# A change to a kernel

A Trainium2 kernel in raw Bass. Each change is traced through the code before it is run; then its result is given, and at the end why.

## The inputs

From the reference program:

~~~python
kernel_name = 'mk_seq_preln_d1_jaxref_r4_4b2a0f'
~~~

The reference program's inputs, by name, type and shape:

~~~text
L0_attn_x: float32 [8, 512, 256]
L0_attn_Wq: float32 [256, 256]
L0_attn_bq: float32 [256]
L0_attn_Wk: float32 [256, 16]
L0_attn_bk: float32 [16]
L0_attn_Wv: float32 [256, 16]
L0_attn_bv: float32 [16]
L0_attn_Wo: float32 [256, 256]
L0_attn_bo: float32 [256]
L0_ffn_W1: float32 [8, 256, 1024]
L0_ffn_b1: float32 [8, 1024]
L0_ffn_W2: float32 [8, 1024, 256]
L0_ffn_b2: float32 [8, 256]
L0_ffn_Wr: float32 [256, 8]
L0_ffn_br: float32 [8]
~~~

## The kernel

This version passes the check below. Parts that the changes do not touch are left out, as marked.

~~~python
from contextlib import ExitStack
import numpy as np
import concourse.bass as bass
from concourse import mybir
F32 = mybir.dt.float32
F32R = mybir.dt.float32r
BF16 = mybir.dt.bfloat16
I32 = mybir.dt.int32
ALU = mybir.AluOpType
ACT = mybir.ActivationFunctionType
AX = mybir.AxisListType
P = 128
B, T, D = 8, 512, 256
H, HD = 16, 16
QT = T // P
KD = D // P
NT = B * QT
N = B * T
E, F = 8, 1024
KF = F // P
EPS = 1e-5
QSCALE = HD ** -0.5
PAIRS = H // 2
GROUPS = H // 4
BIG = -1e38
S_BANKS = 4 + 8 + 16 + 16
HALF_BANKS = S_BANKS // 2
T_BANKS = 10
MAX_BLOCKS = (2 * N + E * (P - 1)) // P
LIST_ROWS = E * (N // P) + 1
PAD = 2 * N
WE = KD * F + KF * D
NBIAS = E * KF + KD + 1
EARLY = 1
PREP = 15
ROUTE = 32
R_SCORES, R_MASKS, R_DIFF, R_RANK = 1, 20, 21, 25
TABLE, ROWS_AT, IDS_AT = 24, 12, 17
C_ID, C_MA, C_MB, C_REV, C_BASE, C_CNT, C_BLK, C_COL, C_IDS = (
    0, 128, 129, 130, 138, 146, 178, 178 + MAX_BLOCKS, 179 + MAX_BLOCKS)
C_END = C_IDS + 2 * QT
CB_ID, CB_S, CB_T, CB_U, CB_ONE, CB_END = 0, 128, 256, 384, 512, 640
def constants():
    row = np.arange(P)
    c = np.zeros((P, C_END), np.float32)
    c[:, C_ID:C_ID + P] = np.eye(P)
    c[:96, C_MA] = (row[:96] % 32) < 16
    c[:96, C_MB] = (row[:96] % 32) >= 16
    c[96:100, C_MA] = [1, 0, 1, 0]
    c[96:100, C_MB] = [0, 1, 0, 1]
    c[:, C_REV:C_REV + E] = E - np.arange(E)
    c[:, C_BASE:C_BASE + E] = N * np.arange(E)
    c[:, C_CNT:C_CNT + N // P] = P * np.arange(N // P)
    c[:, C_BLK:C_BLK + MAX_BLOCKS] = np.arange(MAX_BLOCKS)
    c[:, C_COL] = row
    c[:, C_IDS:C_END] = row[:, None] + (N * np.arange(2)[:, None] + P * np.arange(QT) - T).reshape(1, -1)
    b = np.zeros((P, CB_END), np.float32)
    b[:, CB_ID:CB_ID + P] = np.eye(P)
    b[:, CB_S:CB_S + P] = np.where(row[None, :] > row[:, None], BIG, 0)
    b[:, CB_T:CB_T + P] = np.where(row[:, None] > row[None, :], BIG, 0)
    b[:, CB_U:CB_U + P] = row[:, None] < row[None, :]
    b[:, CB_ONE:CB_ONE + P] = 1
    half = HD // 2
    theta = np.float32(10000.0) ** (-np.arange(half, dtype=np.float32) / np.float32(half))
    freqs = np.arange(T, dtype=np.float32)[:, None] * theta[None, :].astype(np.float32)
    cos, sin = np.cos(freqs).astype(np.float32).T, np.sin(freqs).astype(np.float32).T
    rope = np.zeros((P, 2, T), np.float32)
    for r in range(P):
        d = r % HD
        if d < half:
            rope[r, 0] = cos[d]
            rope[r, 1] = -sin[d] if d < half // 2 else sin[d]
        else:
            rope[r, 0] = 1
    return c, b, rope
def rotation():
    q = HD // 4
    return [i + q if i % HD < q else i - q if i % HD < 2 * q else i for i in range(32)]
def layer(nc, x, Wq, bq, Wk, bk, Wv, bv, Wo, bo, W1, b1, W2, b2, Wr, br, const, constb, rope, out):
    xn2_dram = nc.dram_tensor("xn2_rows", (N, D), F32, kind="Internal").ap()
    list_dram = nc.dram_tensor("expert_lists", (LIST_ROWS * P, 1), I32, kind="Internal").ap()
    y_dram = nc.dram_tensor("expert_rows", (2 * N, D), F32, kind="Internal").ap()
    with ExitStack() as ctx:
        def sem(name):
            return ctx.enter_context(nc.semaphore(name))
        def sb(name, shape, dt=F32, stack=ctx):
            return stack.enter_context(nc.sbuf_tensor(name, shape, dt))
        S = [ctx.enter_context(nc.psum_tensor(f"S{i}", [P, 512], F32)) for i in range(3)]
        TT = [ctx.enter_context(nc.psum_tensor(f"T{i}", [P, 512], F32)) for i in range(2)]
        PV = ctx.enter_context(nc.psum_tensor("PV", [P, 512], F32))
        M = [ctx.enter_context(nc.psum_tensor(f"M{i}", [P, 512], F32)) for i in range(2)]
        Y = [PV, S[2]]
        cst = sb("cst", [P, C_END])
        cstb = sb("cstb", [P, CB_END], BF16)
        ident = cst[:, C_ID:C_ID + P]
        identb = cstb[:, CB_ID:CB_ID + P]
        xres = sb("xres", [P, NT, D])
        gate = sb("gate", [P, 2, NT])
        biasT = sb("biasT", [P, NBIAS])
        blk_expert = sb("blk_expert", [P, MAX_BLOCKS], I32)
        slots = sb("slots", [P, MAX_BLOCKS], I32)
        slot_tok = sb("slot_tok", [P, MAX_BLOCKS], I32)
        b2b = sb("b2b", [P, E, D])
        ffn = ExitStack()
        W = sb("W", [P, E, WE], F32, ffn)
# ... lines 106 to 117 left out
        wkv = sb("wkv", [P, KD, P])
        wo = sb("wo", [P, KD, D])
        wr = sb("wr", [P, KD, E])
        bob = sb("bob", [P, D])
        brb = sb("brb", [P, E])
        brow = sb("brow", [NBIAS, P])
        padrows = sb("padrows", [P, LIST_ROWS], I32)
        minus_half = sb("minus_half", [P, QT])
        ones = sb("ones", [P, T])
        st = [sb(f"st{i}", [P, QT, 6]) for i in range(2)]
        mv = [sb(f"mv{i}", [P, QT, 2]) for i in range(2)]
        veps = [sb(f"veps{i}", [P, QT]) for i in range(2)]
        rstd = [sb(f"rstd{i}", [P, QT]) for i in range(2)]
        xh = [sb(f"xh{i}", [P, QT, D]) for i in range(2)]
        xT = [sb(f"xT{i}", [P, KD, T]) for i in range(2)]
        qraw = sb("qraw", [P, 3, T])
        qrot = sb("qrot", [P, 3, T])
        qhi = sb("qhi", [P, 2, T], F32R)
        qlo = sb("qlo", [P, 2, T], F32R)
        khl = sb("khl", [P, T], F32R)
        KK = [[sb(f"K{p}{s}", [P, T], F32R) for s in range(2)] for p in range(2)]
        QQ = [sb(f"Q{p}", [P, PAIRS, T], F32R) for p in range(2)]
        Va = [sb(f"V{p}", [P, QT, 32]) for p in range(2)]
        nmax = sb("nmax", [P, QT, H])
        nsplit = sb("nsplit", [P, QT, 2 * H], F32R)
        mT = sb("mT", [2 * H, T], F32R)
        prob = sb("prob", [P, T_BANKS, 512])
        oT = sb("oT", [P, GROUPS, T])
        rden = sb("rden", [P, QT, H])
        on = sb("on", [P, QT, D])
        oT2 = sb("oT2", [P, KD, T])
        sc = sb("sc", [P, QT, E])
        tmp = sb("tmp", [P, QT, E])
        oh = sb("oh", [P, 2, QT, E])
        top = sb("top", [P, 2, QT])
        first = sb("first", [P, QT])
        gex = sb("gex", [P, QT])
        gsum = sb("gsum", [P, QT])
        maskb = sb("maskb", [P, QT, E], BF16)
        cum = sb("cum", [P, QT + 1, E])
        cumb = sb("cumb", [P, QT, E], BF16)
        rank = sb("rank", [P, QT, E])
        posf = sb("posf", [P, 2, QT])
# ... lines 161 to 168 left out
        zeros8 = sb("zeros8", [P, E])
        le = sb("le", [P, MAX_BLOCKS, E])
        lec = sb("lec", [P, E])
        lecn = sb("lecn", [P, E])
        colv = sb("colv", [P, 4])
        rowi = sb("rowi", [P, 1], I32)
        ids_r = sb("ids_r", [MAX_BLOCKS, P], I32)
        ids_f = sb("ids_f", [MAX_BLOCKS, P])
        sl_f = sb("sl_f", [P, MAX_BLOCKS])
        sl_g = sb("sl_g", [P, MAX_BLOCKS])
        blk_f = sb("blk_f", [P, MAX_BLOCKS])
        x_in = [sem(f"x_in{i}") for i in range(2)]
        setup_in = sem("setup_in")
        list_init = sem("list_init")
        weights_in = [sem(f"weights_in{e}") for e in range(E)]
        weights_ready = sem("weights_ready")
        prep = sem("prep")
        bias_row = sem("bias_row")
        stats = [sem("stats_ln1"), sem("stats_ln2")]
        aggr = [sem("aggr_ln1"), sem("aggr_ln2")]
        eps_in = [sem("eps_ln1"), sem("eps_ln2")]
        rstd_s = [sem("rstd_ln1"), sem("rstd_ln2")]
        xh_s = [sem("xh_ln1"), sem("xh_ln2")]
        xt_full = [sem("xt_full_ln1"), sem("xt_full_ln2")]
        xt_sb = [sem("xt_sb_ln1"), sem("xt_sb_ln2")]
        bo_added = sem("bo_added")
        qkv_full = sem("qkv_full")
        qkv_sb = sem("qkv_sb")
        shuffled = sem("shuffled")
        cos_mul = sem("cos_mul")
        sin_mul = sem("sin_mul")
        roped = sem("roped")
        hi_s = sem("hi_s")
        klo_s = sem("klo_s")
        ka_s = sem("ka_s")
        split_s = sem("split_s")
        stack_in = [sem("stack_in0"), sem("stack_in1")]
        s_full = sem("s_full")
        s_max = sem("s_max")
        nsplit_s = sem("nsplit_s")
        mt_full = sem("mt_full")
        mt_sb = sem("mt_sb")
        m_in = sem("m_in")
        t_full = sem("t_full")
        exps = sem("exps")
        v_full = sem("v_full")
        v_sb = sem("v_sb")
        pv_full = sem("pv_full")
        ot_sb = sem("ot_sb")
        otr_full = sem("otr_full")
        rden_s = sem("rden_s")
        on_s = sem("on_s")
        ott_full = sem("ott_full")
        ott_sb = sem("ott_sb")
        wo_full = sem("wo_full")
        x2_s = sem("x2_s")
        xn2_out = sem("xn2_out")
# ... lines 226 to 253 left out
        NSETUP = 20
        S_SLOTS = 27
        def steps(eng, prologue, step, last):
            prologue()
            step(0, 0, True, False, True)
            with eng.Fori(0, 2) as j:
                step(2 * j + 1, 1, True, True, True)
                step(2 * j + 2, 0, True, True, True)
            step(5, 1, True, True, True)
            step(6, 0, True, True, False)
            step(7, 1, False, True, False)
            last()
        def half_banks(t):
            for qt, nh in ((0, 4), (1, 2), (2, 1), (3, 1)):
                for h in range(8 * t, 8 * t + 8, nh):
                    yield qt, h, nh
        PARTS = ((0, 1), (2, 0), (1, 1))
        BANKS = [*half_banks(0), *half_banks(1)]
        def banks_of(g, k):
            if g == 0:
                return range(0)
            at = T_BANKS * (g - 1) + k
            return range(min(S_BANKS, S_BANKS * at // S_SLOTS), min(S_BANKS, S_BANKS * (at + 1) // S_SLOTS))
        def blocks(eng, body):
            body(0, 0, True)
            body(1, 1, True)
            with eng.Fori(1, (MAX_BLOCKS - 1) // 2) as j:
                body(2 * j, 0, True)
                body(2 * j + 1, 1, True)
            body(MAX_BLOCKS - 1, 0, False)
        def settle(eng, at):
            if not isinstance(at, int):
                eng.sem_inc(settled, 1)
        assert MAX_BLOCKS % 2 == 1 and S_BANKS % 2 == 0
        block = ctx.enter_context(nc.Block())
        @block.sync
        def _(sp):
            def load(dst, src):
                sp.dma_start(dst, src).then_inc(setup_in, 16)
            for b in range(B):
                if b == 2:
                    load(cst[:, :], const)
                    load(prob[:, 0:2, :].rearrange("p a n -> p (a n)")[:, 0:CB_END], constb)
                    load(wq[:, :, :], Wq.rearrange("(k p) n -> p k n", p=P))
# ... lines 298 to 310 left out
                if b >= 2:
                    sp.wait_ge(x_in[b % 2], 16 * (b // 2))
                sp.dma_start(xres[:, QT * b:QT * b + QT, :],
                             x[b].rearrange("(i p) d -> p i d", p=P)).then_inc(x_in[b % 2], 16)
            sp.wait_ge(prep, 1)
            sp.dma_start(list_dram.rearrange("(p n) a -> p (n a)", p=P), padrows[:, :]).then_inc(list_init, 16)
            def weights(e):
                sp.dma_start(W[:, e, 0:KD * F].rearrange("p (k n) -> p k n", k=KD),
                             W1[e].rearrange("(k p) n -> p k n", p=P)).then_inc(weights_in[e], 16)
                sp.dma_start(W[:, e, KD * F:WE].rearrange("p (k n) -> p k n", k=KF),
                             W2[e].rearrange("(k p) n -> p k n", p=P)).then_inc(weights_in[e], 16)
            def stack(b, par, t):
                sp.wait_ge(split_s, 3 * b + (1 if t == 0 else 3))
                for g in range(4):
                    pair = 4 * t + g
                    for part, src in ((0, qhi), (1, qhi), (2, qlo)):
                        sp.dma_start(QQ[par][32 * part:32 * part + 32, pair, :].bitcast(F32),
                                     src[32 * g:32 * g + 32, t, :].bitcast(F32)).then_inc(stack_in[t], 16)
            def prologue():
                stack(0, 0, 0)
                stack(0, 0, 1)
                maxima_in(0, 0)
                for e in range(EARLY):
                    weights(e)
                sp.dma_start(b2b[:, :, :], b2.partition_broadcast(P)).then_inc(weights_in[0], 16)
            def maxima_in(b, par):
                sp.wait_ge(mt_sb, b + 1)
                for part in range(2):
                    for one in range(2):
                        at = H * part + one
                        sp.dma_start(QQ[par][96 + 2 * part + one:97 + 2 * part + one, :, :].bitcast(F32),
                                     mT[at:at + H - 1:2, :].bitcast(F32)).then_inc(m_in, 16)
            def step(s, par, a, d, _):
                if a:
                    stack(s + 1, 1 - par, 0)
                    stack(s + 1, 1 - par, 1)
                if d:
                    store(s - 1)
                if a:
                    maxima_in(s + 1, 1 - par)
            def store(b):
                sp.wait_ge(xh_s[1], QT * b + QT)
                sp.dma_start(xn2_dram[bass.ds(T * b, T), :].rearrange("(i p) d -> p i d", p=P),
                             xh[1][:, :, :]).then_inc(xn2_out, 16)
            steps(sp, prologue, step, lambda: store(B - 1))
            sp.wait_ge(table, TABLE)
            sp.wait_ge(xn2_out, 16 * B)
            for e in range(EARLY, E):
                weights(e)
            for e in range(E):
                sp.wait_ge(weights_in[e], 48 if e == 0 else 32)
                sp.sem_inc(weights_ready, 1)
            for i in range(2):
                sp.wait_ge(scat[i], 16 * ((MAX_BLOCKS + 1 - i) // 2))
            sp.wait_ge(f2_full, MAX_BLOCKS)
            yv = y_dram.rearrange("(c i p) d -> p c i d", p=P, c=2)
            for b in range(B):
                for c in range(2):
                    sp.dma_start(W[:, b // 2, 2048 * (b % 2) + 1024 * c:2048 * (b % 2) + 1024 * (c + 1)]
                                 .rearrange("p (i d) -> p i d", d=D),
                                 yv[:, c, QT * b:QT * b + QT, :]).then_inc(y_in[b], 16)
            for b in range(B):
                sp.wait_ge(sum_s, QT * b + QT)
                sp.dma_start(out[b].rearrange("(i p) d -> p i d", p=P),
                             xres[:, QT * b:QT * b + QT, :]).then_inc(out_done, 16)
            sp.wait_ge(out_done, 16 * B)
        @block.gpsimd
        def _(pool):
            def rsqrt(n, b):
                pool.wait_ge(eps_in[n], b + 1)
                pool.tensor_tensor(rstd[n][:, :], veps[n][:, :], minus_half[:, :], ALU.pow).then_inc(rstd_s[n], 1)
            def rope_one(b, i, t, rows):
                pool.wait_ge(shuffled, 3 * b + i + 1)
                raw = qraw[0:rows, t, :]
                pool.tensor_tensor(raw, raw, ropes[0:rows, 0, :], ALU.mult).then_inc(cos_mul, 1)
            def rope_all(b):
                rope_one(b, 0, 0, P)
                rope_one(b, 1, 2, 96)
                rope_one(b, 2, 1, P)
            def add_bo(b):
                pool.wait_ge(xh_s[0], QT * b + QT)
                xb = xres[:, bass.ds(QT * b, QT), :]
                pool.tensor_tensor(xb, xb, bob[:, :].unsqueeze(1).broadcast_to([P, QT, D]),
                                   ALU.add).then_inc(bo_added, 1)
            def scatter_ids(b):
                pool.wait_ge(route, ROUTE * b + ROUTE)
                settle(pool, b)
                for c in range(2):
                    for i in range(QT):
                        pool.indirect_dma_start(
                            out=list_dram[:, :], out_offset=bass.IndirectOffsetOnAxis(ap=pos[:, c, i:i + 1], axis=0),
                            in_=idi[:, c, i:i + 1], in_offset=None).then_inc(listed, 16)
            def prologue():
                pool.wait_ge(prep, 2)
                rsqrt(0, 0)
                pool.wait_ge(setup_in, 16 * NSETUP)
                rsqrt(0, 1)
                rope_all(0)
                add_bo(0)
                pool.wait_ge(list_init, 16)
            def step(s, par, a, d, ln):
                if a:
                    rope_all(s + 1)
                    add_bo(s + 1)
                if d:
                    rsqrt(1, s - 1)
                if ln:
                    rsqrt(0, s + 2)
                if d:
                    scatter_ids(s - 1)
            def last():
                rsqrt(1, B - 1)
                scatter_ids(B - 1)
            steps(pool, prologue, step, last)
            pool.wait_ge(table, ROWS_AT)
            pool.wait_ge(listed, 16 * 2 * QT * B)
            pool.indirect_dma_start(
                out=ids_r[:, :], out_offset=None, in_=list_dram.rearrange("(r n) a -> r (n a)", n=P),
                in_offset=bass.IndirectOffsetOnAxis(ap=rowi[0:MAX_BLOCKS, 0:1], axis=0)).then_inc(rows_in, 16)
            pool.wait_ge(table, TABLE)
            pool.wait_ge(xn2_out, 16 * B)
            def gather(t, par, again):
                if again:
                    pool.wait_ge(gath[par], 8 * (t - par))
                    pool.wait_ge(xgt_full, t - 1)
                pool.tensor_copy(tok_now[par][:, :], slot_tok[:, bass.ds(t, 1)]).then_inc(now_s, 1)
                pool.wait_ge(now_s, t + 1)
                settle(pool, t)
                pool.indirect_dma_start(
                    out=xg[par][:, :], out_offset=None, in_=xn2_dram[:, :],
                    in_offset=bass.IndirectOffsetOnAxis(ap=tok_now[par][:, 0:1], axis=0)).then_inc(gath[par], 16)
            def scatter(t, par, again):
                if again:
                    pool.wait_ge(scat[par], 8 * (t - par))
                pool.tensor_copy(slot_now[par][:, :], slots[:, bass.ds(t, 1)]).then_inc(snow_s, 1)
                pool.wait_ge(y_s, t + 1)
                pool.wait_ge(snow_s, t + 1)
                settle(pool, t)
                pool.indirect_dma_start(
                    out=y_dram[:, :], out_offset=bass.IndirectOffsetOnAxis(ap=slot_now[par][:, 0:1], axis=0),
                    in_=yrow[par][:, :], in_offset=None, bounds_check=2 * N - 1,
                    oob_is_err=False).then_inc(scat[par], 16)
            for t in range(2):
                gather(t, t, False)
            for t in range(2):
                gather(t + 2, t, True)
                scatter(t, t, False)
            with pool.Fori(1, (MAX_BLOCKS - 3) // 2) as j:
                for par in range(2):
                    gather(2 * j + par + 2, par, True)
                    scatter(2 * j + par, par, True)
            gather(MAX_BLOCKS - 1, 0, True)
            for t in range(MAX_BLOCKS - 3, MAX_BLOCKS):
                scatter(t, t % 2, True)
        @block.scalar
        def _(act):
            def evac_xT(n, b, k):
                act.wait_ge(xt_full[n], KD * b + k + 1)
                if n == 0 and not (isinstance(b, int) and b == 0):
                    act.wait_ge(qkv_full, 3 * b)
                if n == 1 and not (isinstance(b, int) and b == 0):
                    act.wait_ge(sc_full, b)
                act.activation(xT[n][:, k, :], M[1 - k if n == 0 else k][:, :], ACT.Copy).then_inc(xt_sb[n], 1)
            def evac_qkv(b, i):
                t, bank = PARTS[i]
                act.wait_ge(qkv_full, 3 * b + i + 1)
                if not (isinstance(b, int) and b == 0):
                    act.wait_ge(split_s, 3 * b)
                    act.wait_ge(v_full, 2 * b)
                bias = biasT[:, E * KF + t:E * KF + t + 1]
                act.activation(qraw[:, t, :], M[bank][:, :], ACT.Identity, bias=bias,
                               scale=1.0 if t == 2 else QSCALE).then_inc(qkv_sb, 1)
            def evac_v(b, par):
                for u in range(2):
                    act.wait_ge(v_full, 2 * b + u + 1)
                    if not (isinstance(b, int) and b < 2):
                        act.wait_ge(pv_full, 3 * GROUPS * (b - 1))
                    act.activation(Va[par][:, 2 * u:2 * u + 2, 0:HD],
                                   M[u][:, 0:64].rearrange("p (i w) -> p i w", w=32)[:, :, 0:HD],
                                   ACT.Copy).then_inc(v_sb, 1)
            def exp_bank(s, g, k):
                stage = 0 if k < 4 else 1 if k < 8 else 2
                act.wait_ge(t_full, GROUPS * T_BANKS * s + T_BANKS * g + k + 1)
                if not (isinstance(s, int) and s == 0 and g == 0):
                    act.wait_ge(pv_full, 3 * GROUPS * s + 3 * g + stage - 2)
                act.activation(prob[:, k, :], TT[k % 2][:, :], ACT.Exp).then_inc(exps, 1)
            def evac_oT(s, g):
                act.wait_ge(pv_full, 3 * GROUPS * s + 3 * g + 3)
                if not (isinstance(s, int) and s == 0):
                    act.wait_ge(otr_full, QT * s)
                act.activation(oT[:, g, :], PV[:, :], ACT.Copy).then_inc(ot_sb, 1)
            def evac_oTT(b, k):
                act.wait_ge(ott_full, KD * b + k + 1)
                if not (isinstance(b, int) and b == 0):
                    act.wait_ge(wo_full, 2 * b)
                act.activation(oT2[:, k, :], M[k][:, :], ACT.Copy).then_inc(ott_sb, 1)
            def gate_exp(b):
                act.wait_ge(route, ROUTE * b + R_DIFF)
                act.activation(gex[:, :], gex[:, :], ACT.Exp).then_inc(gexp, 1)
            def prologue():
                act.wait_ge(prep, PREP)
                for k in range(KD):
                    evac_xT(0, 0, k)
                for i in range(3):
                    evac_qkv(0, i)
                evac_v(0, 0)
                evac_mT(0)
            def evac_mT(b):
                act.wait_ge(mt_full, b + 1)
                if not (isinstance(b, int) and b == 0):
                    act.wait_ge(m_in, 64 * b)
                act.activation(mT[:, :], M[0][0:2 * H, :], ACT.Copy).then_inc(mt_sb, 1)
# ... lines 523 to 546 left out
            def last():
                for k in range(KD):
                    evac_oTT(B - 1, k)
                for k in range(KD):
                    evac_xT(1, B - 1, k)
                gate_exp(B - 1)
            steps(act, prologue, step, last)
            def evac_xgT(t, par):
                act.wait_ge(xgt_full, t + 1)
                if not (isinstance(t, int) and t < 2):
                    act.wait_ge(f1_full, 2 * t - 2)
                act.activation(xgT[par][:, :, :], M[0][:, 0:D].rearrange("p (k n) -> p k n", k=KD),
                               ACT.Copy).then_inc(xgt_sb, 1)
            def evac_h1(t):
                act.wait_ge(f1_full, 2 * t + 2)
                if not (isinstance(t, int) and t == 0):
                    act.wait_ge(htr_full, 2 * t)
                act.activation(hs[:, 512:1024], S[1][:, :], ACT.Copy).then_inc(hs1, 1)
# ... lines 565 to 567 left out
            def body(t, par, following):
                if following:
                    evac_xgT(t + 1, 1 - par)
                for c in range(2):
                    act.wait_ge(z_s, 2 * t + c + 1)
                    half = hT[:, 4 * c:4 * c + 4, :]
                    act.activation(half, half, ACT.Gelu_apprx_tanh).then_inc(gelu_s, 1)
                if following:
                    evac_h1(t + 1)
            blocks(act, body)
        @block.vector
        def _(dve):
            def tile_of(b, i):
                return xres[:, bass.ds(QT * b + i, 1), :].rearrange("p a d -> p (a d)")
            def ln_stats(n, b, par):
# ... lines 583 to 594 left out
                dve.wait_ge(aggr[n], QT * b + QT)
                dve.tensor_scalar(veps[n][:, :], mv[n][:, :, 1], EPS, None, ALU.add).then_inc(eps_in[n], 1)
            def ln_apply(n, b):
                dve.wait_ge(rstd_s[n], b + 1)
                if not (isinstance(b, int) and b == 0):
                    dve.wait_ge(xt_full[n], KD * b)
                    if n == 1:
                        dve.wait_ge(xn2_out, 16 * b)
                for i in range(QT):
                    dve.tensor_scalar(xh[n][:, i, :], tile_of(b, i),
                                      mv[n][:, i, 0:1], rstd[n][:, i:i + 1], ALU.subtract, ALU.mult)\
                       .then_inc(xh_s[n], 1)
            def shuffle_one(b, i, t):
                dve.wait_ge(qkv_sb, 3 * b + i + 1)
                settle(dve, b)
                dve.stream_shuffle(qrot[:, t, :], qraw[:, t, :], ROT).then_inc(shuffled, 1)
            def sin_one(b, i, t, rows):
                dve.wait_ge(shuffled, 3 * b + i + 1)
                rot = qrot[0:rows, t, :]
                dve.tensor_tensor(rot, rot, ropes[0:rows, 1, :], ALU.mult).then_inc(sin_mul, 1)
            def add_one(b, i, t, rows):
                dve.wait_ge(cos_mul, 3 * b + i + 1)
                dve.wait_ge(sin_mul, 3 * b + i + 1)
                dve.tensor_tensor(qraw[0:rows, t, :], qraw[0:rows, t, :], qrot[0:rows, t, :],
                                  ALU.add).then_inc(roped, 1)
# ... lines 620 to 628 left out
                shuffle_one(b, 2, 1)
                sin_one(b, 2, 1, P)
                add_one(b, 2, 1, P)
                split_q(b, 2, 1)
            def split_q(b, i, t):
                dve.wait_ge(roped, 3 * b + i + 1)
                if not (isinstance(b, int) and b == 0):
                    dve.wait_ge(stack_in[t], 16 * 12 * b)
                dve.tensor_copy(qhi[:, t, :], qraw[:, t, :]).then_inc(hi_s, 1)
                dve.wait_ge(hi_s, 3 * b + i + 1)
                dve.tensor_tensor(qlo[:, t, :], qraw[:, t, :], qhi[:, t, :].bitcast(F32),
                                  ALU.subtract).then_inc(split_s, 1)
            def split_k(b, par):
                dve.wait_ge(roped, 3 * b + 2)
                dve.tensor_copy(khl[0:96, :], qraw[0:96, 2, :]).then_inc(hi_s, 1)
                dve.wait_ge(hi_s, 3 * b + 2)
                dve.tensor_tensor(khl[32:64, :], qraw[32:64, 2, :], khl[32:64, :].bitcast(F32),
                                  ALU.subtract).then_inc(klo_s, 1)
                dve.wait_ge(klo_s, b + 1)
                if not (isinstance(b, int) and b < 2):
                    dve.wait_ge(t_full, GROUPS * T_BANKS * (b - 1))
                dve.tensor_scalar(KK[par][0][:, :], khl[:, :].bitcast(F32), cst[:, C_MA:C_MA + 1], None,
                                  ALU.mult).then_inc(ka_s, 1)
                dve.tensor_scalar(KK[par][1][:, :], khl[:, :].bitcast(F32), cst[:, C_MB:C_MB + 1], None,
                                  ALU.mult).then_inc(split_s, 1)
            def maxima(b, n):
                qt, h, nh = BANKS[n]
                w = P * (qt + 1)
                dve.wait_ge(s_full, S_BANKS * b + n + 1)
                dve.tensor_reduce(nmax[:, qt, h:h + nh], S[n % 3][:, 0:nh * w].rearrange("p (h w) -> p h w", h=nh),
                                  AX.X, ALU.max, negate=True).then_inc(s_max, 1)
            def split_maxima(b):
                dve.wait_ge(s_max, S_BANKS * b + S_BANKS)
                if not (isinstance(b, int) and b == 0):
                    dve.wait_ge(mt_full, b)
                dve.tensor_copy(nsplit[:, :, 0:H], nmax[:, :, :]).then_inc(nsplit_s, 1)
                dve.wait_ge(nsplit_s, 2 * b + 1)
                dve.tensor_tensor(nsplit[:, :, H:2 * H], nmax[:, :, :], nsplit[:, :, 0:H].bitcast(F32),
                                  ALU.subtract).then_inc(nsplit_s, 1)
            def normalise(b, i):
                bank = M[i % 2][:, :].rearrange("p (h w) -> p h w", w=32)
                dve.wait_ge(otr_full, QT * b + i + 1)
                dve.reciprocal(rden[:, i, :], bank[:, :, HD]).then_inc(rden_s, 1)
                dve.wait_ge(rden_s, QT * b + i + 1)
                if not (isinstance(b, int) and b == 0):
                    dve.wait_ge(ott_full, KD * b)
                dve.tensor_tensor(on[:, i, :].rearrange("p (h d) -> p h d", d=HD), bank[:, :, 0:HD],
                                  rden[:, i, :].unsqueeze(2).broadcast_to([P, H, HD]), ALU.mult).then_inc(on_s, 1)
            def residual(b, u):
                dve.wait_ge(wo_full, 2 * b + u + 1)
                dve.wait_ge(bo_added, b + 1)
                two = xres[:, bass.ds(QT * b + 2 * u, 2), :]
                dve.tensor_tensor(two, M[u][:, :].rearrange("p (i d) -> p i d", i=2), two, ALU.add)\
                   .then_inc(x2_s, 1)
            def over_experts(ap):
                return ap.unsqueeze(2).broadcast_to([P, QT, E])
            def over_tiles(at):
                return cst[:, at:at + E].unsqueeze(1).broadcast_to([P, QT, E])
            def after(b, n):
                dve.wait_ge(route, ROUTE * b + n)
            def route_first(b):
                dve.wait_ge(sc_full, b + 1)
                dve.tensor_tensor(sc[:, :, :], M[0][:, 0:QT * E].rearrange("p (i e) -> p i e", e=E),
                                  brb[:, :].unsqueeze(1).broadcast_to([P, QT, E]), ALU.add).then_inc(route, 1)
                after(b, 1)
                dve.tensor_reduce(top[:, 0, :], sc[:, :, :], AX.X, ALU.max).then_inc(route, 1)
                after(b, 2)
                dve.tensor_tensor(tmp[:, :, :], sc[:, :, :], over_experts(top[:, 0, :]), ALU.is_equal).then_inc(route, 1)
                after(b, 3)
                dve.tensor_tensor(tmp[:, :, :], tmp[:, :, :], over_tiles(C_REV), ALU.mult).then_inc(route, 1)
            def route_first_end(b):
                after(b, 4)
                dve.tensor_reduce(first[:, :], tmp[:, :, :], AX.X, ALU.max).then_inc(route, 1)
                after(b, 5)
                dve.tensor_tensor(oh[:, 0, :, :], tmp[:, :, :], over_experts(first[:, :]), ALU.is_equal)\
                   .then_inc(route, 1)
            def route_second(b):
                after(b, 6)
                dve.scalar_tensor_tensor(out=tmp[:, :, :], in0=oh[:, 0, :, :], scalar=-3e38, in1=sc[:, :, :],
                                         op0=ALU.mult, op1=ALU.add).then_inc(route, 1)
                after(b, 7)
                dve.tensor_reduce(top[:, 1, :], tmp[:, :, :], AX.X, ALU.max).then_inc(route, 1)
                after(b, 8)
                dve.tensor_tensor(tmp[:, :, :], tmp[:, :, :], over_experts(top[:, 1, :]), ALU.is_equal).then_inc(route, 1)
                after(b, 9)
                dve.tensor_tensor(tmp[:, :, :], tmp[:, :, :], over_tiles(C_REV), ALU.mult).then_inc(route, 1)
            def route_second_end(b):
                after(b, 10)
                dve.tensor_reduce(first[:, :], tmp[:, :, :], AX.X, ALU.max).then_inc(route, 1)
                after(b, 11)
                dve.tensor_tensor(oh[:, 1, :, :], tmp[:, :, :], over_experts(first[:, :]), ALU.is_equal)\
                   .then_inc(route, 1)
                after(b, 12)
                dve.tensor_tensor(tmp[:, :, :], oh[:, 0, :, :], oh[:, 1, :, :], ALU.add).then_inc(route, 1)
# ... lines 723 to 738 left out
            def route_gates(b):
                dve.wait_ge(gexp, b + 1)
                dve.tensor_scalar(gsum[:, :], gex[:, :], 1.0, None, ALU.add).then_inc(route, 1)
                after(b, 22)
                dve.reciprocal(gate[:, 0, bass.ds(QT * b, QT)], gsum[:, :]).then_inc(route, 1)
                after(b, 23)
                dve.tensor_tensor(gate[:, 1, bass.ds(QT * b, QT)], gex[:, :], gate[:, 0, bass.ds(QT * b, QT)],
                                  ALU.mult).then_inc(route, 1)
            def route_places(b):
                dve.wait_ge(rank_full, b + 1)
                dve.tensor_tensor(rank[:, :, :], M[1][:, 0:QT * E].rearrange("p (i e) -> p i e", e=E),
                                  over_tiles(C_BASE), ALU.add).then_inc(route, 1)
                for c in range(2):
                    after(b, 25 + 2 * c)
                    dve.tensor_tensor(tmp[:, :, :], oh[:, c, :, :], rank[:, :, :], ALU.mult).then_inc(route, 1)
                    after(b, 26 + 2 * c)
                    dve.tensor_reduce(posf[:, c, :], tmp[:, :, :], AX.X, ALU.add).then_inc(route, 1)
# ... lines 756 to 758 left out
                dve.tensor_copy(pos[:, :, :], posf[:, :, :]).then_inc(route, 1)
                dve.tensor_scalar(idf[:, :, :], idf[:, :, :], float(T), None, ALU.add).then_inc(route, 1)
                after(b, 31)
                dve.tensor_copy(idi[:, :, :], idf[:, :, :]).then_inc(route, 1)
            def prologue():
                dve.memset(padrows[:, :], PAD).then_inc(prep, 1)
                dve.memset(minus_half[:, :], -0.5).then_inc(prep, 1)
                dve.memset(ones[:, :], 1.0).then_inc(prep, 1)
                for v in Va:
                    dve.memset(v[:, :, HD:32], 1.0).then_inc(prep, 1)
                dve.memset(zeros8[:, :], 0.0).then_inc(prep, 1)
                dve.memset(cum[:, 0, :], 0.0).then_inc(prep, 1)
                dve.wait_ge(prep, 3)
                dve.tensor_copy(khl[96:128, :], ones[96:128, :]).then_inc(prep, 1)
                ln_stats(0, 0, 0)
                ln_apply(0, 0)
                dve.wait_ge(setup_in, 16 * NSETUP)
                dve.tensor_copy(cstb[:, :], prob[:, 0:2, :].rearrange("p a n -> p (a n)")[:, 0:CB_END])\
                   .then_inc(prep, 1)
                dve.tensor_copy(wkv[:, :, 0:96].rearrange("p k (r d) -> p k r d", d=HD),
                                wkv1[:, :, 0:HD].unsqueeze(2).broadcast_to([P, KD, 6, HD])).then_inc(prep, 1)
                dve.tensor_copy(wkv[:, :, 96:128].rearrange("p k (r d) -> p k r d", d=HD),
                                wkv1[:, :, HD:2 * HD].unsqueeze(2).broadcast_to([P, KD, 2, HD])).then_inc(prep, 1)
                dve.tensor_copy(idf[:, :, :], cst[:, C_IDS:C_END].rearrange("p (c i) -> p c i", c=2)).then_inc(prep, 1)
                dve.wait_ge(bias_row, 1)
                at = E * KF
                dve.tensor_copy(biasT[:, 0:at], M[0][:, 0:at]).then_inc(prep, 1)
                dve.tensor_scalar(biasT[:, at:at + KD], M[0][:, at:at + KD], QSCALE, None, ALU.mult).then_inc(prep, 1)
                dve.tensor_copy(biasT[:, at + KD:NBIAS], M[0][:, at + KD:NBIAS]).then_inc(prep, 1)
                ln_stats(0, 1, 1)
                heads_of(0, 0)
                ln_apply(0, 1)
                for n in range(S_BANKS):
                    maxima(0, n)
                split_maxima(0)
# ... lines 794 to 847 left out
            ROT = rotation()
            steps(dve, prologue, step, last)
            def did(n):
                dve.wait_ge(table, n)
# ... lines 852 to 863 left out
            did(5)
            dve.tensor_scalar(lec[:, :], ends[:, :], cst[:, C_COL:C_COL + 1], None, ALU.is_le).then_inc(table, 1)
            did(6)
            dve.tensor_reduce(colv[:, 0:1], lec[:, :], AX.X, ALU.add).then_inc(table, 1)
            dve.tensor_tensor(lecn[:, :], lec[:, :], nblk[:, :], ALU.mult).then_inc(table, 1)
            did(8)
            dve.tensor_reduce(colv[:, 1:2], lecn[:, :], AX.X, ALU.add).then_inc(table, 1)
            did(9)
            dve.scalar_tensor_tensor(out=colv[:, 2:3], in0=colv[:, 0:1], scalar=float(N // P),
                                     in1=cst[:, C_COL:C_COL + 1], op0=ALU.mult, op1=ALU.add).then_inc(table, 1)
            did(10)
            dve.tensor_tensor(colv[:, 3:4], colv[:, 2:3], colv[:, 1:2], ALU.subtract).then_inc(table, 1)
            did(11)
            dve.tensor_scalar(rowi[:, :], colv[:, 3:4], float(LIST_ROWS - 1), None, ALU.min).then_inc(table, 1)
            dve.tensor_tensor(le[:, :, :], ends[:, :].unsqueeze(1).broadcast_to([P, MAX_BLOCKS, E]),
                              cst[:, C_BLK:C_BLK + MAX_BLOCKS].unsqueeze(2).broadcast_to([P, MAX_BLOCKS, E]),
# ... lines 880 to 882 left out
            did(14)
            dve.tensor_scalar(blk_f[:, :], blk_f[:, :], float(E - 1), None, ALU.min).then_inc(table, 1)
            did(15)
            dve.tensor_copy(blk_expert[:, :], blk_f[:, :]).then_inc(table, 1)
            dve.wait_ge(rows_in, 16)
            dve.tensor_copy(ids_f[:, :], ids_r[:, :]).then_inc(table, 1)
            dve.wait_ge(slots_full, 1)
            dve.tensor_copy(sl_f[:, :], M[1][:, 0:MAX_BLOCKS]).then_inc(table, 1)
            did(18)
            dve.tensor_copy(slots[:, :], sl_f[:, :]).then_inc(table, 1)
            for n in (19, 21):
                did(n)
                dve.tensor_scalar(sl_g[:, :], sl_f[:, :], float(N), -float(N), ALU.is_ge, ALU.mult).then_inc(table, 1)
                did(n + 1)
                dve.tensor_tensor(sl_f[:, :], sl_f[:, :], sl_g[:, :], ALU.add).then_inc(table, 1)
# ... lines 898 to 900 left out
            def evac_h0(t):
                dve.wait_ge(f1_full, 2 * t + 1)
                if not (isinstance(t, int) and t == 0):
                    dve.wait_ge(htr_full, 2 * t)
                dve.tensor_copy(hs[:, 0:512], S[0][:, :]).then_inc(hs0, 1)
# ... lines 906 to 923 left out
            for b in range(B):
                dve.wait_ge(y_in[b], 32)
                yb = W[:, b // 2, 2048 * (b % 2):2048 * (b % 2) + 2048].rearrange("p (c i d) -> p c i d", c=2, d=D)
                for c, done in ((0, half_sum), (1, sum_s)):
                    for i in range(QT):
# ... lines 929 to 931 left out
                        dve.scalar_tensor_tensor(out=xres[:, t, :], in0=yb[:, c, i, :], scalar=gate[:, c, t:t + 1],
                                                 in1=xres[:, t, :], op0=ALU.mult, op1=ALU.add).then_inc(done, 1)
        @block.tensor
        def _(pe):
            def transposes(dst, srcs, width, done):
                for i, src in enumerate(srcs):
                    last = pe.transpose(dst[:, width * i:width * i + width], src, ident)
                last.then_inc(done, 1)
            def xT_of(n, b, k):
                pe.wait_ge(xh_s[n], QT * b + QT)
                if n == 1:
                    if k == 0:
                        pe.wait_ge(x2_s, 2 * b + 1)
                    else:
                        pe.wait_ge(x2_s, 2 * b + 2)
                    bank = M[k]
                else:
                    if isinstance(b, int) and b == 0:
                        pe.wait_ge(prep, PREP)
                    elif k == 0:
                        pe.wait_ge(v_sb, 2 * b)
                    else:
                        pe.wait_ge(mt_sb, b)
                    bank = M[1 - k]
                transposes(bank, [xh[n][:, i, P * k:P * k + P] for i in range(QT)], P, xt_full[n])
            def project(b, i):
                t, bank = PARTS[i]
                if i == 0:
                    pe.wait_ge(xt_sb[0], KD * b + 2)
                if i == 2:
                    pe.wait_ge(qkv_sb, 3 * b + 1)
                for k in range(KD):
                    w = wkv[:, k, :] if t == 2 else wq[:, k, P * t:P * t + P]
                    last = pe.matmul(M[bank][:, :], w, xT[0][:, k, :], start=(k == 0), stop=(k == KD - 1))
                last.then_inc(qkv_full, 1)
            def v_rows(b, d):
                pe.wait_ge(qkv_sb, 3 * b + 3)
                settle(pe, b)
                for u in range(2):
                    if d:
                        pe.wait_ge(route, ROUTE * (b - 2) + (R_SCORES, R_RANK)[u])
                        settle(pe, b)
                    for i in range(2):
                        at = P * (2 * u + i)
                        last = pe.transpose(M[u][:, 32 * i:32 * i + 32], qraw[96:128, 2, at:at + P],
                                            ident[96:128, 96:128])
                    last.then_inc(v_full, 1)
            def scores_bank(b, par, n):
                qt, h0, nh = BANKS[n]
                if n == 0:
                    pe.wait_ge(split_s, 3 * b + 2)
                if n % HALF_BANKS == 0:
                    pe.wait_ge(stack_in[n // HALF_BANKS], 16 * 12 * b + 16 * 12)
                if not (isinstance(b, int) and b == 0 and n < 3):
                    pe.wait_ge(s_max, S_BANKS * b + n - (1 if n < 2 else 2))
                w = P * (qt + 1)
                for i in range(nh):
                    h = h0 + i
                    pe.matmul(S[n % 3][:, w * i:w * i + w], QQ[par][0:96, h // 2, P * qt:P * qt + P],
                              KK[par][h % 2][0:96, 0:w], start=True, stop=True)
                    last = pe.matmul(S[n % 3][:, w * i + P * qt:w * i + w], identb, cstb[:, CB_S:CB_S + P],
                                     start=False, stop=True, skip_group_check=True)
                last.then_inc(s_full, 1)
            def max_rows(b):
                pe.wait_ge(nsplit_s, 2 * b + 2)
                pe.wait_ge(v_sb, 2 * b + 1)
                for i in range(QT):
                    last = pe.transpose(M[0][0:2 * H, P * i:P * i + P], nsplit[:, i, :].bitcast(F32), ident)
                last.then_inc(mt_full, 1)
            def soft_part(par, bank, at, h, kt):
                w = T - P * kt
                pe.matmul(bank[:, at:at + w], KK[par][h % 2][0:100, P * kt:P * kt + P],
                          QQ[par][0:100, h // 2, P * kt:T], start=True, stop=True)
                return pe.matmul(bank[:, at:at + P], identb, cstb[:, CB_T:CB_T + P],
                                 start=False, stop=True, skip_group_check=True)
            def soft_bank(s, par, g, k):
                n = T_BANKS * g + k
                if not (isinstance(s, int) and s == 0 and n < 2):
                    pe.wait_ge(exps, GROUPS * T_BANKS * s + n - 1)
                bank = TT[k % 2]
                if k < 4:
                    last = soft_part(par, bank, 0, 4 * g + k, 0)
                elif k < 8:
                    soft_part(par, bank, 0, 4 * g + k - 4, 1)
                    last = soft_part(par, bank, 3 * P, 4 * g + k - 4, 3)
                else:
                    soft_part(par, bank, 0, 4 * g + 2 * (k - 8), 2)
                    last = soft_part(par, bank, 2 * P, 4 * g + 2 * (k - 8) + 1, 2)
                last.then_inc(t_full, 1)
            def pv(s, par, g, stage):
                pe.wait_ge(exps, GROUPS * T_BANKS * s + T_BANKS * g + (4, 8, 10)[stage])
                if stage == 0:
                    pe.wait_ge(v_sb, 2 * s + 2)
                    if not (isinstance(s, int) and s == 0 and g == 0):
                        pe.wait_ge(ot_sb, GROUPS * s + g)
                for kt in ((0,), (1, 3), (2,))[stage]:
                    for j in range(4):
                        slot, at = {0: (j, 0), 1: (4 + j, 0), 3: (4 + j, 3 * P), 2: (8 + j // 2, 2 * P * (j % 2))}[kt]
                        last = pe.matmul(PV[32 * j:32 * j + 32, P * kt:T], Va[par][:, kt, :],
                                         prob[:, slot, at:at + T - P * kt], start=(kt == 0), stop=(kt == 2),
                                         skip_group_check=True)
                last.then_inc(pv_full, 1)
            def heads_rows(b, i, before):
                if i == 0:
                    pe.wait_ge(ot_sb, GROUPS * b + GROUPS)
                if i < 2:
                    before(i)
                else:
                    pe.wait_ge(on_s, QT * b + i - 1)
                transposes(M[i % 2], [oT[:, g, P * i:P * i + P] for g in range(GROUPS)], P, otr_full)
            def heads_back(b, k):
                pe.wait_ge(on_s, QT * b + QT)
                transposes(M[k], [on[:, i, P * k:P * k + P] for i in range(QT)], P, ott_full)
            def output(b, u):
                pe.wait_ge(ott_sb, KD * b + 2)
                for j in range(2):
                    for k in range(KD):
                        at = P * (2 * u + j)
                        last = pe.matmul(M[u][:, D * j:D * j + D], oT2[:, k, at:at + P], wo[:, k, :],
                                         start=(k == 0), stop=(k == KD - 1))
                last.then_inc(wo_full, 1)
            def router(b):
                pe.wait_ge(xt_sb[1], KD * b + 2)
                for i in range(QT):
                    for k in range(KD):
                        last = pe.matmul(M[0][:, E * i:E * i + E], xT[1][:, k, P * i:P * i + P], wr[:, k, :],
                                         start=(k == 0), stop=(k == KD - 1))
                last.then_inc(sc_full, 1)
            def ranks(b):
                pe.wait_ge(route, ROUTE * b + R_MASKS)
                pe.matmul(M[1][:, 0:QT * E], cstb[:, CB_U:CB_U + P], maskb[:, :, :].rearrange("p i e -> p (i e)"),
                          start=True, stop=False)
                pe.matmul(M[1][:, 0:QT * E], cstb[:, CB_ONE:CB_ONE + P], cumb[:, :, :].rearrange("p i e -> p (i e)"),
                          start=False, stop=True).then_inc(rank_full, 1)
            def prologue():
                pe.wait_ge(setup_in, 16 * NSETUP)
                pe.transpose(M[0][:, 0:NBIAS], brow[:, :], ident[0:NBIAS, 0:NBIAS]).then_inc(bias_row, 1)
                xT_of(0, 0, 0)
                xT_of(0, 0, 1)
                for i in range(3):
                    project(0, i)
                v_rows(0, False)
                for n in range(S_BANKS):
                    scores_bank(0, 0, n)
                max_rows(0)
            def step(s, par, a, d, _):
                pe.wait_ge(m_in, 64 * s + 64)
                def before(i):
                    if a:
                        pe.wait_ge(qkv_sb, 3 * s + 3 + (2, 3)[i])
                    elif i == 0:
                        pe.wait_ge(mt_sb, s + 1)
                    else:
                        pe.wait_ge(v_sb, 2 * s + 2)
                for g in range(GROUPS):
                    for k in range(T_BANKS):
                        if a and (g, k) == (0, 2):
                            xT_of(0, s + 1, 0)
# ... lines 1090 to 1120 left out
            def last():
                b = B - 1
                for i in range(QT):
                    heads_rows(b, i, lambda i: pe.wait_ge(route, ROUTE * (b - 1) + (R_SCORES, R_RANK)[i]))
                heads_back(b, 0)
                heads_back(b, 1)
                output(b, 0)
                output(b, 1)
                xT_of(1, b, 0)
                xT_of(1, b, 1)
                router(b)
                ranks(b)
# ... lines 1133 to 1136 left out
            pe.wait_ge(table, IDS_AT)
            pe.transpose(M[1][:, 0:MAX_BLOCKS], ids_f[:, :], ident[0:MAX_BLOCKS, 0:MAX_BLOCKS]).then_inc(slots_full, 1)
            pe.wait_ge(table, TABLE)
            def block_xT(t, par):
                pe.wait_ge(gath[par], 8 * (t - par) + 16)
                if not (isinstance(t, int) and t == 0):
                    pe.wait_ge(xgt_sb, t)
                transposes(M[0], [xg[par][:, P * k:P * k + P] for k in range(KD)], P, xgt_full)
# ... lines 1145 to 1156 left out
            def hidden_T(t):
                for c in range(2):
                    pe.wait_ge((hs0, hs1)[c], t + 1)
                    if not (isinstance(t, int) and t == 0):
                        pe.wait_ge(z_s, 2 * t)
                    transposes(TT[c], [hs[:, P * k:P * k + P] for k in range(4 * c, 4 * c + 4)], P, htr_full)
# ... lines 1163 to 1176 left out
            def body(t, par, following):
                if following:
                    block_xT(t + 1, 1 - par)
                hidden_T(t)
                if following:
                    layer1(t + 1, 1 - par)
                layer2(t, par)
            blocks(pe, body)
_INS = ["L0_attn_x", "L0_attn_Wq", "L0_attn_bq", "L0_attn_Wk", "L0_attn_bk", "L0_attn_Wv", "L0_attn_bv",
        "L0_attn_Wo", "L0_attn_bo", "L0_ffn_W1", "L0_ffn_b1", "L0_ffn_W2", "L0_ffn_b2", "L0_ffn_Wr", "L0_ffn_br"]
def kernel(**inputs):
# ... lines 1188 to 1195 left out
    for name, a in named:
        arrays[f"in_{name}"] = a
        args.append(nc.dram_tensor(f"in_{name}", a.shape, _mybir.dt.from_np(a.dtype), kind="ExternalInput").ap())
    args.append(nc.dram_tensor("out", (B, T, D), _mybir.dt.float32, kind="ExternalOutput").ap())
# ... lines 1200 to 1203 left out
~~~

## The check

Each version is built for the chip and then run in the instruction-level simulator with its race detector on. The run must end, and the outputs must be finite and agree with the reference within bounds. A version can fail by a data race, a semaphore race, a deadlock, NaN or inf, wrong values, a read of memory that it has not written, or a refusal by the build. The simulator fills memory that was never written with NaN and refuses most reads of bytes that still belong to an earlier tile. The race detector takes semaphore waits and drains, with what follows from them, as order. Queue order serves between TensorE's matmuls and transposes, except in the row-tile case below; on another engine it does not order a compute instruction's write after an earlier compute instruction's read, whatever the distance. It also counts as data races, when nothing orders them, two engines on one PSUM bank and 32-partition quadrant, reads included; two matmuls from different row tiles of one tiling mode into one bank and quadrant; and two Pool instructions in which different Q7 cores both read or both write the same 16 partitions, the cores being counted from each operand's start partition. A wait on an engine's compute instruction covers its earlier compute instructions. Most reads of SBUF or PSUM bytes last written under another tensor's name are refused, padding included.

## Change 1, to the kernel above

~~~diff
--- before.py
+++ after.py
@@ -36,8 +36,8 @@
 ROUTE = 32
 R_SCORES, R_MASKS, R_DIFF, R_RANK = 1, 20, 21, 25
 TABLE, ROWS_AT, IDS_AT = 24, 12, 17
-C_ID, C_MA, C_MB, C_REV, C_BASE, C_CNT, C_BLK, C_COL, C_IDS = (
-    0, 128, 129, 130, 138, 146, 178, 178 + MAX_BLOCKS, 179 + MAX_BLOCKS)
+C_ID, C_MA, C_MB, C_SA, C_SB, C_REV, C_BASE, C_CNT, C_BLK, C_COL, C_IDS = (
+    0, 128, 129, 130, 131, 132, 140, 148, 180, 180 + MAX_BLOCKS, 181 + MAX_BLOCKS)
 C_END = C_IDS + 2 * QT
 CB_ID, CB_S, CB_T, CB_U, CB_ONE, CB_END = 0, 128, 256, 384, 512, 640
 def constants():
@@ -46,6 +46,7 @@
     c[:, C_ID:C_ID + P] = np.eye(P)
     c[:96, C_MA] = (row[:96] % 32) < 16
     c[:96, C_MB] = (row[:96] % 32) >= 16
+    c[:, C_SA:C_SB + 1] = c[:, C_MA:C_MB + 1]
     c[96:100, C_MA] = [1, 0, 1, 0]
     c[96:100, C_MB] = [0, 1, 0, 1]
     c[:, C_REV:C_REV + E] = E - np.arange(E)
@@ -136,6 +137,7 @@
         qlo = sb("qlo", [P, 2, T], F32R)
         khl = sb("khl", [P, T], F32R)
         KK = [[sb(f"K{p}{s}", [P, T], F32R) for s in range(2)] for p in range(2)]
+        KS = [sb(f"KS{s}", [P, T], F32R) for s in range(2)]
         QQ = [sb(f"Q{p}", [P, PAIRS, T], F32R) for p in range(2)]
         Va = [sb(f"V{p}", [P, QT, 32]) for p in range(2)]
         nmax = sb("nmax", [P, QT, H])
@@ -200,7 +202,9 @@
         roped = sem("roped")
         hi_s = sem("hi_s")
         klo_s = sem("klo_s")
+        ks_s = sem("ks_s")
         ka_s = sem("ka_s")
+        q_zero = sem("q_zero")
         split_s = sem("split_s")
         stack_in = [sem("stack_in0"), sem("stack_in1")]
         s_full = sem("s_full")
@@ -329,6 +333,7 @@
             def prologue():
                 stack(0, 0, 0)
                 stack(0, 0, 1)
+                sp.wait_ge(q_zero, 2)
                 maxima_in(0, 0)
                 for e in range(EARLY):
                     weights(e)
@@ -401,6 +406,8 @@
                             out=list_dram[:, :], out_offset=bass.IndirectOffsetOnAxis(ap=pos[:, c, i:i + 1], axis=0),
                             in_=idi[:, c, i:i + 1], in_offset=None).then_inc(listed, 16)
             def prologue():
+                for q in QQ:
+                    pool.memset(q[96:128, :, :].bitcast(F32), 0.0).then_inc(q_zero, 1)
                 pool.wait_ge(prep, 2)
                 rsqrt(0, 0)
                 pool.wait_ge(setup_in, 16 * NSETUP)
@@ -647,6 +654,9 @@
                 dve.wait_ge(klo_s, b + 1)
                 if not (isinstance(b, int) and b < 2):
                     dve.wait_ge(t_full, GROUPS * T_BANKS * (b - 1))
+                for one in range(2):
+                    dve.tensor_scalar(KS[one][:, :], khl[:, :].bitcast(F32), cst[:, C_SA + one:C_SA + one + 1], None,
+                                      ALU.mult).then_inc(ks_s, 1)
                 dve.tensor_scalar(KK[par][0][:, :], khl[:, :].bitcast(F32), cst[:, C_MA:C_MA + 1], None,
                                   ALU.mult).then_inc(ka_s, 1)
                 dve.tensor_scalar(KK[par][1][:, :], khl[:, :].bitcast(F32), cst[:, C_MB:C_MB + 1], None,
@@ -987,8 +997,8 @@
                 w = P * (qt + 1)
                 for i in range(nh):
                     h = h0 + i
-                    pe.matmul(S[n % 3][:, w * i:w * i + w], QQ[par][0:96, h // 2, P * qt:P * qt + P],
-                              KK[par][h % 2][0:96, 0:w], start=True, stop=True)
+                    pe.matmul(S[n % 3][:, w * i:w * i + w], QQ[par][:, h // 2, P * qt:P * qt + P],
+                              KS[h % 2][:, 0:w], start=True, stop=True)
                     last = pe.matmul(S[n % 3][:, w * i + P * qt:w * i + w], identb, cstb[:, CB_S:CB_S + P],
                                      start=False, stop=True, skip_group_check=True)
                 last.then_inc(s_full, 1)
@@ -1000,8 +1010,8 @@
                 last.then_inc(mt_full, 1)
             def soft_part(par, bank, at, h, kt):
                 w = T - P * kt
-                pe.matmul(bank[:, at:at + w], KK[par][h % 2][0:100, P * kt:P * kt + P],
-                          QQ[par][0:100, h // 2, P * kt:T], start=True, stop=True)
+                pe.matmul(bank[:, at:at + w], KK[par][h % 2][:, P * kt:P * kt + P],
+                          QQ[par][:, h // 2, P * kt:T], start=True, stop=True)
                 return pe.matmul(bank[:, at:at + P], identb, cstb[:, CB_T:CB_T + P],
                                  start=False, stop=True, skip_group_check=True)
             def soft_bank(s, par, g, k):
@@ -1065,6 +1075,7 @@
                           start=False, stop=True).then_inc(rank_full, 1)
             def prologue():
                 pe.wait_ge(setup_in, 16 * NSETUP)
+                pe.wait_ge(q_zero, 2)
                 pe.transpose(M[0][:, 0:NBIAS], brow[:, :], ident[0:NBIAS, 0:NBIAS]).then_inc(bias_row, 1)
                 xT_of(0, 0, 0)
                 xT_of(0, 0, 1)
~~~

### Trace

1. The hunks in order.
- Constants: two new columns `C_SA=130`, `C_SB=131` in `cst`; `C_REV` and later columns move by 2; `C_END` grows by 2.
- `c[:, C_SA:C_SB + 1] = c[:, C_MA:C_MB + 1]`, placed before rows 96:100 of `C_MA`, `C_MB` are set.
- New SBUF tensors `KS[0]`, `KS[1]`, `[P, T]` F32R, with no parity index.
- New semaphores `ks_s`, `q_zero`.
- SP prologue: `sp.wait_ge(q_zero, 2)` before `maxima_in(0, 0)`.
- Pool prologue: memset of `QQ[p][96:128]` to 0 through `.bitcast(F32)`, one increment of `q_zero` each.
- `split_k`: two `tensor_scalar` writes of `KS[one]` from `khl`.
- `scores_bank`: operands become `QQ[par][:, ...]` and `KS[h % 2][:, 0:w]`, 128 partitions instead of 96.
- `soft_part`: 128 partitions instead of 100.
- PE prologue: `pe.wait_ge(q_zero, 2)`.

2. Constants. Do the moved columns keep their widths? `C_REV` 132 to 140 (8), `C_BASE` 140 to 148 (8), `C_CNT` 148 to 180 (32), `C_BLK` 180 to 251 with `MAX_BLOCKS = (8192 + 1016) // 128 = 71`, `C_COL` 251, `C_IDS` 252, `C_END` 260. All widths hold, and the printed lines use names. At the time of the copy, rows 96:128 of `C_MA` and `C_MB` are still zero, so `C_SA` and `C_SB` are zero there.

3. Values. Rows 96:128 of `khl` are 1 from `dve.tensor_copy(khl[96:128, :], ones[96:128, :])`. `KS` rows 96:128 are therefore 1 × 0 = 0, and rows 0:96 equal those of `KK`. In the scores, `QQ` rows 96:100 hold 0 or finite maxima of an earlier batch, multiplied by zero. In `soft_part`, `KK` rows 100:128 are 0 and `QQ` rows 100:128 are the memset's zeros. No product meets NaN, since the memset fills every row that no DMA writes. The sums are unchanged.

4. `q_zero`. Two increments, both waits ask for 2, the full count. The memsets are Pool's first instructions and wait on nothing, so no cycle forms. SP's `stack` writes partitions 0:96 without this wait; the memset writes 96:128, disjoint bytes. The batch-1 `maxima_in` is issued by SP after the prologue wait, which closes it for `QQ[1]`. The two memsets start on the same partition 96, so the same cores serve the same partitions. The next Pool instruction, `rsqrt(0, 0)`, writes `rstd[0]` on all 128 partitions counted from 0. Counted from each operand's start partition, the memset has cores 0 and 1 on partitions 96:128, and `rsqrt` has cores 6 and 7 writing those partitions. Is there an order between them? `pool.wait_ge(prep, 2)` and `pool.wait_ge(eps_in[0], 1)` come from DVE. The DVE lines up to `ln_stats(0, 0, 0)` wait on `prep` and on the input load; none of the printed ones follows from `q_zero`. Pool itself has no `wait_ge(q_zero, ...)`. The check counts "different Q7 cores both write the same 16 partitions" as a data race, and the Trainium skill, "GPSIMD Engine Reference", states that consecutive Pool instructions are no barrier between Q7 cores. On the printed lines this pair is unordered and is met at the very start of the run. Part of `ln_stats` is left out, but the diff adds no `q_zero` wait to it, and PE's wait on `q_zero` reaches DVE first through `bias_row`, which DVE waits on after `ln_stats(0, 0, 0)`.

5. `KS`, read after write. `scores_bank` at `n == 0` waits `split_s >= 3b + 2`. With `PARTS` order, increments per batch are `split_q` t=0, `split_k`, `split_q` t=1: for b=0 the value 2 is the `KK[par][1]` write, for b=7 the value 23. The `KS` writes precede it on DVE, and a wait on a compute instruction covers the earlier compute instructions of that engine. Their read of `khl` follows `dve.wait_ge(klo_s, b + 1)`. Ordered.

6. `KS`, write after read. `KS` is single-buffered: `split_k(b+1)` overwrites what `scores_bank(b, ·, 43)` read. For b = 1 `split_k` has no `t_full` wait, so another chain is needed. DVE runs `maxima(b, n)` with `dve.wait_ge(s_full, 44b + n + 1)` for all 44 banks, in the prologue for b=0 and in step s for b=s+1. `heads_of(b+1)` belongs to the next step, after the wait `s_full >= 44b + 44` on the same queue. For b=0 that is 44, for b=6 it is 308. Also PE begins step s with `m_in >= 64s + 64`, which follows `split_maxima(s)`, and projects batch s+1 only afterwards. Both chains order the overwrite.

7. `khl` rewritten by the next batch against the new reads: `split_k(b+1)` waits `roped`, which follows `evac_qkv` with `act.wait_ge(split_s, 3b')`, covering the earlier DVE reads. Closed by that wait.

8. `QQ[par][96:100]` is now read by `scores_bank`, and `maxima_in(b, par)` writes it by DMA. Write after read: `sp.wait_ge(mt_sb, b + 1)` follows `max_rows(b)`, which waits `nsplit_s >= 2b + 2`, which follows `s_max >= 44b + 44`. All score matmuls of batch b are done. Read after the earlier write: batch b reads rows written by `maxima_in(b−2)`; PE waited `m_in >= 64(b−2) + 64` at step b−2. For b=2 that is 64 at step 0. For b=0 and 1 the rows come from the memset, closed by PE's `q_zero` wait.

9. Operand legality. The memset writes an F32R tensor through an F32 view, and a matmul then reads it as F32R. The DMAs into `QQ` use the same view, but they are DMAs, while the compute writes to F32R tensors (`khl`, `qhi`, `KK`) are made as F32R. Whether the build accepts an F32 engine write feeding an F32R matmul, the Trainium skill does not say. The start partition 96 with 32 partitions is a whole quadrant. This stays open as a possible refusal.

10. Space. `KS` adds 2 × 512 × 4 = 4096 bytes a partition, `cst` 8 bytes. `W` alone is 8 × 4096 × 4 = 131072 and `xres` 32768, with `QQ` 32768 and `prob` 20480 on top, which already exceeds the partition; lines 106 to 117 must release `W` before the attention tensors, so the total cannot be formed. Without `W`, the printed attention tensors leave ample room for 4 KiB. The change adds two more semaphores.

11. Partly left out: `step`, `heads_of`, `ln_stats`, `kernel`, lines 106 to 117; nothing is assumed of them beyond the order visible in the printed calls.

12. Weighing. Values, `KS` ordering and the `QQ` maxima rows close. The refusal in step 9 would come first but rests on unknown builder behaviour. The pair in step 4, the memset of `q[96:128]` and the following `rsqrt(0, 0)` writing partitions 96:128 from other cores with no Pool wait on `q_zero`, is unordered on every schedule and matches a case the check names. The forecast is a data race in the Pool prologue.

Verdict before the run: it fails with a data race (chance of passing: 30 in 100).

### Result

The version failed with a data race.

~~~text
RaceCondition: Serialization hazard (Pool instruction with Q7 core 0 writing SBUF partitions 96-111 then Pool instruction with Q7 core 6 writing SBUF partitions 96-111): the earlier instruction is Pool instruction #6 and engine Pool is only synchronized with Pool instructions through #4 when the current instruction issues; two Q7 cores both reading, or both writing, the same 16 SBUF partitions at the same time can corrupt data and hang the Pool engine (seen on trn2 hardware). Make the Pool engine wait for the earlier instruction's completion before it issues the current one.
Earlier instruction:
I-410 :  PL Memset out=[dt.float32@Q1_set+393216:[[4096, 32], [1, 4096]]] mode=Const constant=0  update:S[q_zero]++1
Current instruction:
I-413 :  PL TensorTensor wait:S[eps_ln1]>=1 out=[dt.float32@rstd0_set:[[4, 128], [1, 4]]] in=[dt.float32@veps0_set:[[4, 128], [1, 4]], dt.float32@minus_half_set:[[4, 128], [1, 4]]] op=AluOpType.pow  update:S[rstd_ln1]++1
~~~

## Trying a fix

Step 4 already found this pair. I-410 is the `Q1` memset, Pool instruction #6, core 0 on partitions 96-111. I-413 is `rsqrt(0, 0)`, core 6 there, issued with Pool known complete only through #4. Pool needs its own wait for `q_zero` at 2.

~~~diff
--- before.py
+++ after.py
@@ -409,4 +409,5 @@
                 for q in QQ:
                     pool.memset(q[96:128, :, :].bitcast(F32), 0.0).then_inc(q_zero, 1)
+                pool.wait_ge(q_zero, 2)
                 pool.wait_ge(prep, 2)
                 rsqrt(0, 0)
~~~

Two memsets give `q_zero` exactly 2, so Pool holds `rsqrt(0, 0)` until both have completed. The memsets wait on nothing, so the wait cannot deadlock, and later Pool instructions are covered too. The remaining risk is a second fault behind this early one, in the `KS` overwrite or the new reads of `QQ` rows 96:100. Steps 5 to 8 order those, and the F32 memset has reached a simulated instruction, so a pass is likely. Chance of passing: 88 in 100.

The patched version passed the check.

The run confirms that one Pool wait for `q_zero` at 2 closes the race and that the check finds nothing behind it; the patched version was not run on a chip. The patch cures the fault and keeps the whole change. It gives up only the overlap of the memsets with the Pool work after them. The two memsets need no wait between them, since both start at partition 96 and they write different tensors.

## Why change 1 failed

The check's rule decides the case: two Pool instructions that no wait or explicit drain orders race when different Q7 cores both read or both write the same 16 partitions, cores counted from each operand's start partition, whichever tensors they touch. Here both write. Before the change `rsqrt(0, 0)` had no memset ahead of it, and the printed Pool compute operands all start at partition 0. The Trainium skill, "GPSIMD Engine Reference", says consecutive Pool instructions are no barrier between cores. This kernel was not run on a chip.

The trace in hindsight. Step 4 decided it: its core count and the missing Pool wait both hold. Other clauses are false, without effect on the verdict. Step 11 said that nothing was assumed of the left-out lines, yet step 6 placed `heads_of(b+1)` in the left-out `step`, and step 10 guessed at the release of `W`. Step 10 also said that its partial sum exceeds the partition: it recounts to 217088 bytes, above the usable 208 KiB but below the physical 224 KiB. Step 4 called the memsets Pool's first instructions, which holds for the printed Pool block, though the message's numbering starts earlier. The patched version keeps the F32 memset into `QQ` and the single-buffered `KS`, so step 9's doubt about a refusal is settled: it builds, and the space suffices.

To carry over. When Pool instructions have operands that start at different partitions, count the cores from each start and compare the instructions that both read or both write the same partitions, even in different tensors. Where the cores differ, a wait of Pool that follows from the earlier instruction's completion, or an explicit drain of Pool, must come before the later one is issued. The wait may be on that instruction's semaphore, on that of a later Pool compute instruction if the earlier one is a compute instruction too, or on something another engine does after such a wait.
